# A change to a kernel

A Trainium2 kernel in raw Bass for eight cores. Each change is traced through the code before it is run; then its result is given, and at the end why.

## The inputs

From the reference program:

~~~python
kernel_name = 'mk_flamingo_gated_d2_seqx_r4_2a418d'
~~~

The reference program's inputs, by name, type and shape, before any split over the cores:

~~~text
x: float32 [8, 100, 256]
ctx_768: float32 [8, 361, 192]
mask_BxS2_bk0: bool [8, 361]
g_xattn: float32 [2]
g_ffn: float32 [2]
L0_xattn_Wq: float32 [256, 512]
L0_xattn_Wk: float32 [192, 512]
L0_xattn_Wv: float32 [192, 512]
L0_xattn_Wo: float32 [512, 256]
L0_xattn_bo: float32 [256]
L0_ffn_wf: float32 [256, 256]
L0_ffn_uf: float32 [256, 256]
L0_ffn_bf: float32 [256]
L0_ffn_wi: float32 [256, 256]
L0_ffn_ui: float32 [256, 256]
L0_ffn_bi: float32 [256]
L0_ffn_wc: float32 [256, 256]
L0_ffn_uc: float32 [256, 256]
L0_ffn_bc: float32 [256]
L0_ffn_wo: float32 [256, 256]
L0_ffn_uo: float32 [256, 256]
L0_ffn_bo: float32 [256]
L0_ffn_in_c: float32 [256]
L1_xattn_ln_x_g: float32 [192]
L1_xattn_ln_x_b: float32 [192]
L1_xattn_ln_l_g: float32 [256]
L1_xattn_ln_l_b: float32 [256]
L1_xattn_qn_g: float32 [64]
L1_xattn_kn_g: float32 [64]
L1_xattn_Wq: float32 [256, 256]
L1_xattn_Wkv: float32 [512, 192]
L1_xattn_Wlkv: float32 [512, 256]
L1_xattn_Wo: float32 [256, 256]
L1_xattn_bo: float32 [256]
L1_ffn_router_w: float32 [32, 256]
L1_ffn_router_bias: float32 [32]
L1_ffn_gate_w: float32 [32, 128, 256]
L1_ffn_up_w: float32 [32, 128, 256]
L1_ffn_down_w: float32 [32, 256, 128]
L1_ffn_sgate_w: float32 [512, 256]
L1_ffn_sup_w: float32 [512, 256]
L1_ffn_sdown_w: float32 [256, 512]
~~~

## The kernel

This version passes the check below. Parts that the changes do not touch are left out, as marked.

~~~python
import concourse.bass as bass
from concourse import mybir
from contextlib import ExitStack
NCORES = 8
NB = 8
S = 100
D = 256
KD = D // 128
C = 192
CR = C - 128
L = 361
LE = L + 1
LT = 3
LP = LT * 128
LR = L - 2 * 128
H0 = 8
H1 = 4
DH = 64
I0 = H0 * DH
I1 = H1 * DH
NK1 = LP + S
NE = 32
NSH = 4
GROUP = 4
NGROUPS = (NSH + NE) // GROUP
PART = GROUP * D
EARLY_GROUPS = 2
BIG = 1e30
HEADS0 = NB * H0
LNX_G, LNX_B, LNL_G, LNL_B, QN_G, KN_G, IN_C, BF, BI, BC = 0, 2, 4, 6, 8, 9, 10, 12, 14, 16
NCOLS = 18
WF_, WI_, WC_, OVER_CELL, WO_, UO_ = 0, 1, 2, 3, 6, 7
# ... lines 33 to 39 left out
        for n, (key, kind) in enumerate(seq):
# ... lines 41 to 48 left out
    def bank(self, key):
        return self.banks[self.at[key]]
    def done(self, key):
        return self.at[key] + 1
    def emptied(self, key):
        return self.count[key]
    def before(self, key):
        at = self.at[key]
        same = [n for n in range(at) if self.banks[n] is self.banks[at]]
        return self.left[same[-1]] if same else None
def build(nc, x, consts_in, ctx, ctx_t, mask, rows, w0, wo0, wffn, wlat, wctx, wo1, wrt, wmoe, ident_in, out):
    F = mybir.dt.float32
    R = mybir.dt.float32r
    BF16 = mybir.dt.bfloat16
    ALU = mybir.AluOpType
    ACT = mybir.ActivationFunctionType
    AX = mybir.AxisListType
    with ExitStack() as stack, ExitStack() as early, ExitStack() as late:
        def sb(name, shape, dt=F, where=stack):
            return where.enter_context(nc.sbuf_tensor(name, shape, dt))
        def sem(name):
            return stack.enter_context(nc.semaphore(name))
        ident = sb("ident", [128, 128])
        ROWS = 4 + NE
# ... lines 73 to 77 left out
        unit = sb("unit", [128, 1])
# ... lines 79 to 82 left out
        mask8 = sb("mask8", [1, L], mybir.dt.uint8)
        maskb = sb("maskb", [1, NK1], BF16)
        bob = sb("bob", [S, 2, D])
        X = sb("X", [S, NB, D])
# ... lines 87 to 90 left out
        MV = sb("MV", [S, 4, NB, 2])
        RS = sb("RS", [S, 4, NB])
        P = sb("P", [S, 3, 512])
# ... lines 94 to 99 left out
        WF = sb("WF", [128, 8, KD, D])
# ... lines 101 to 119 left out
        def chunks(ap, k):
            return ap.rearrange("p (k n) -> p k n", k=k)
        w_raw = [sb(f"w_raw{i}", [128, 3 * PART]) for i in range(EARLY_GROUPS)]
        HALF = KD * I0 // 2
        raw_k, raw_v, raw_q = (w_raw[0][:, i * KD * I0:(i + 1) * KD * I0] for i in range(3))
        def half_of(slot, i):
            return chunks(slot[:, i * HALF:(i + 1) * HALF], KD)
        def in_slot1(lo, n, k):
            return chunks(w_raw[1][:, lo:lo + n], k)
# ... lines 129 to 136 left out
        cT = sb("cT", [128, 2, 2, LE], F, early)
        cTs = [sb(n, [128, 2, 2, LE], R, early) for n in ("cTH", "cTL")]
# ... lines 139 to 169 left out
        hid = PTs
        late.close()
        bank = [stack.enter_context(nc.psum_tensor(f"bank{i}", [128, 512], F)) for i in range(8)]
        def part(g, p):
            return w_raw[g][:, p * PART:(p + 1) * PART]
        names = ["ld_x", "ld_xrest", "ld_small", "ld_wv", "ld_wo", "ld_ctok", "ld_l1", "ld_wf", "ld_mask", "stored",
                 "init",
                 "link",
                 "plink",
                 "tanh_g", "whi", "zeroed", "biased", "k_split", "q_split", "wv_split", "wo_split", "ct_split",
                 "st0", "rs0", "xn0", "st1", "rs1", "xn1",
                 "j1", "e1a", "e1v", "h1",
                 "scored", "maxed", "expd", "ptd", "pt_a", "pt_v", "pvd", "normed",
                 "celld", "own_x", "own_t",
                 "cst", "crs", "cnd", "kss", "knd", "mask_set",
                 "hx_done", "thd", "st2", "rs2", "z2d", "ztd", "zt_a", "zt_v", "qkd", "vd", "sqd", "qss", "rqd", "qknd",
                 "qktd", "qt_v", "kt_a", "v_a", "scored1", "maxed1", "expd1", "ptd1", "pt1_a", "pt1_v", "pvd1", "normed1",
                 "otd1", "ot_v", "ot_a", "wod1", "st3", "rs3", "y3d", "ytd", "yt_v", "yt_a",
                 "logd", "lsub", "lexp", "w_done",
                 "gate_d", "up_d", "sild", "hidd", "downd", "summed"]
        sems = {n: sem(n) for n in names}
        (ld_x, ld_xrest, ld_small, ld_wv, ld_wo, ld_ctok, ld_l1, ld_wf, ld_mask, stored, init, link, plink,
         tanh_g, whi, zeroed, biased, k_split, q_split, wv_split, wo_split, ct_split, st0, rs0, xn0, st1, rs1, xn1, j1, e1a, e1v, h1,
         scored, maxed, expd, ptd, pt_a, pt_v, pvd, normed, celld, own_x, own_t, cst, crs, cnd, kss, knd, mask_set,
         hx_done, thd, st2, rs2, z2d, ztd, zt_a, zt_v, qkd, vd, sqd, qss, rqd, qknd, qktd, qt_v, kt_a, v_a,
         scored1, maxed1, expd1, ptd1, pt1_a, pt1_v, pvd1, normed1, otd1, ot_v, ot_a, wod1, st3, rs3, y3d, ytd, yt_v, yt_a,
         logd, lsub, lexp, w_done, gate_d, up_d, sild, hidd, downd, summed) = (sems[n] for n in names)
        ld_ct = [sem("ld_ct0"), sem("ld_ct1")]
        ld_wk = [sem("ld_wk0"), sem("ld_wk1")]
        ld_wq = [sem("ld_wq0"), sem("ld_wq1")]
        ld_we = [sem(f"ld_we{g}") for g in range(NGROUPS)]
        def around0(p, place):
            b, c = divmod(p, H0 // 2)
            n = b + 1
            table = {(0, 0): [("v", b, 2), ("ot", b - 1)], (0, 1): [("k", b, 2), ("q", b, 1), ("gc", b - 2)],
                     (1, 0): [("xt", n), ("wo", b - 1)], (1, 1): [("k", b, 3), ("k", n, 0)],
                     (2, 0): [("v", n, 0), ("x1", b - 1)], (2, 1): [("q", n, 0), ("gf", b - 1)],
                     (3, 0): [("k", n, 1)], (3, 1): [("v", n, 1), ("gi", b - 1)]}
            keys = [key for key in table[c, place] if 0 <= key[1] < NB and (key[0] not in ("xt", "q") or key[1] % 2 == 0)]
            if place == 1 and c and b == 2:
                keys.append(("ct", c - 1))
            if place == 1 and b == NB - 1:
                keys += [[("kv", 0)], [("kv", 1), ("kv", 2)], [], []][c]
            return keys
        BEFORE0 = [("xt", 0), ("k", 0, 0), ("q", 0, 0)]
        FIRST0 = [("k", 0, 1), ("v", 0, 0), ("v", 0, 1)]
        AFTER0 = [("ot", NB - 1), ("gc", NB - 2), ("wo", NB - 1)] + [("kt", i) for i in range(LT)] + [(n, NB - 1) for n in ("x1", "gf", "gi", "gc")]
        def left_by(key):
            if key[0] == "v":
                return "dve" if key[2] == LT - 1 else "act"
            if key[0] in ("wo", "ct"):
                return "dve"
            return "act" if key[0] in ("x1", "gf", "gi", "gc", "kv", "kt") else "both"
        J1 = Jobs([bank[i] for i in (4, 5, 0, 1, 6)], [bank[1], bank[6], bank[0]], [bank[i] for i in (4, 5, 3)],
                  [(key, left_by(key)) for key in BEFORE0 + FIRST0 + [k for p in range(HEADS0 // 2) for i in range(2) for k in around0(p, i)] + AFTER0])
        SBANK = [bank[2], bank[3]]
        AHEAD = len(SBANK)
        SB1 = [bank[2], bank[3], bank[0], bank[1]]
        PB1 = [bank[4], bank[5], bank[6], bank[7]]
        ZT, OT, YT = [bank[3], bank[0]], [bank[3], bank[4]], [bank[1], bank[3]]
        GATE, UP, DOWN = [bank[4], bank[5]], [bank[6], bank[7]], [bank[0], bank[1], bank[2], bank[3]]
        SUMS = 1 + NE
        block = stack.enter_context(nc.Block())
        @block.sync
        def _(sp):
            def load_ct(b):
                s = b % 2
                if b >= 2:
                    sp.wait_ge(ct_split, b - 1)
                sp.dma_start(cT[:, s, :, :], chunks(ctx_t[b], KD)).then_inc(ld_ct[s], 16)
            def load_half(slot, g, i, done):
                sp.dma_start(slot[:, i * HALF:(i + 1) * HALF], w0[g, i]).then_inc(done[i], 16)
            def load_group(g):
                sp.dma_start(w_raw[g][:, :], wmoe[g, :, :]).then_inc(ld_we[g], 16)
# ... lines 244 to 257 left out
            sp.dma_start(X[:, 2:NB, :], chunks(x[:, 2 * D:NB * D], NB - 2)).then_inc(ld_xrest, 16)
            sp.wait_ge(k_split, 2)
            sp.dma_start(raw_k, wo0).then_inc(ld_wo, 16)
            sp.dma_start(WF[:, :, :, :], wffn.rearrange("p (g k n) -> p g k n", g=8, k=KD)).then_inc(ld_wf, 16)
# ... lines 262 to 265 left out
            sp.dma_start(Wrt[:, :, :], chunks(wrt, KD)).then_inc(ld_l1, 16)
            sp.dma_start(mask8[:, :], mask).then_inc(ld_mask, 16)
            load_ct(2)
            sp.wait_ge(q_split, 2)
            sp.wait_ge(wv_split, 1)
            sp.wait_ge(wo_split, 1)
            load_group(0)
            for b in range(3, NB):
                load_ct(b)
            sp.wait_ge(j1, J1.done(("kt", LT - 1)))
            load_group(1)
            sp.wait_ge(pvd, HEADS0)
            sp.wait_ge(j1, J1.done(("wo", NB - 1)))
            for g in range(EARLY_GROUPS, NGROUPS):
                load_group(g)
# ... lines 281 to 284 left out
        def _(pool):
            chain = [0]
            def own_result(ins):
                chain[0] += 1
                ins.then_inc(plink, 1)
                pool.wait_ge(plink, chain[0])
            def power(dst, src, width):
                return pool.tensor_tensor(dst, src, nhalf[0:dst.shape[0], 0:width], ALU.pow)
            pool.memset(nhalf[:, :], -0.5).then_inc(init, 1)
            pool.memset(unit[:, :], 1.0).then_inc(init, 1)
            pool.memset(onesb[:, :], 1.0).then_inc(init, 1)
            pool.memset(twos[:, :], 2.0).then_inc(init, 1)
            def split_ct(b):
                s = b % 2
                pool.wait_ge(ld_ct[s], 16 * (b // 2 + 1))
                pool.wait_ge(ct_split, b)
                if b >= 2:
                    pool.wait_ge(j1, J1.done(("k", b - 2, H0 // 2 - 1)))
                own_result(pool.tensor_tensor(cTs[0][:, s, :, :], cT[:, s, :, :], unit[:, 0:1].unsqueeze(2).broadcast_to([128, 2, LE]), ALU.mult))
                pool.tensor_tensor(cTs[1][:, s, :, :], cT[:, s, :, :], cTs[0][:, s, :, :].bitcast(F), ALU.subtract).then_inc(ct_split, 1)
            pool.wait_ge(init, 4)
            def power0(b):
                pool.wait_ge(st0, b + 1)
                power(RS[:, 0, b:b + 1], MV[:, 0, b, 1:2], 1).then_inc(rs0, 1)
            def power1(b):
                pool.wait_ge(st1, b + 1)
                power(RS[:, 1, b:b + 1], MV[:, 1, b, 1:2], 1).then_inc(rs1, 1)
            def choose(dst, src, b, done):
                width = src.shape[0]
                if b == 0:
                    pool.tensor_scalar(dst, src, ownb[0:width, 0:1], None, ALU.mult).then_inc(done, 1)
                else:
                    n = 1
# ... lines 318 to 322 left out
                    own_result(pool.tensor_scalar(part, src, ownb[0:width, b:b + 1], None, ALU.mult))
                    pool.wait_ge(done, b)
                    pool.tensor_tensor(dst, dst, part, ALU.add).then_inc(done, 1)
                    pool.wait_ge(done, b + 1)
            def choose_x(b):
                pool.wait_ge(e1v, J1.emptied(("wo", b))[1])
                choose(Xo[:, :], X[:, b, :], b, own_x)
            def choose_t(b):
                pool.wait_ge(e1a, J1.emptied(("x1", b))[1])
                choose(xT2o[:, :, :], xT2[:, b % 2, :, :], b, own_t)
            power0(0)
            power0(1)
            pool.wait_ge(whi, 3)
            pool.tensor_tensor(Wq0L[:, :, 0:256], half_of(raw_q, 0), W0H[:, 2, :, 0:256].bitcast(F), ALU.subtract).then_inc(q_split, 1)
            pool.wait_ge(whi, 4)
            src = chunks(raw_v, KD)
            own_result(pool.tensor_tensor(Wkv0L[:, 1, :], src[:, 0, :], W0H[:, 1, 0, :].bitcast(F), ALU.subtract))
            pool.tensor_tensor(W0H[CR:128, 1, 1, :], src[CR:128, 1, :], W0H[CR:128, 1, 1, :].bitcast(F), ALU.subtract).then_inc(wv_split, 1)
            pool.wait_ge(whi, 6)
            pool.tensor_tensor(Wq0L[:, :, 256:512], half_of(raw_q, 1), W0H[:, 2, :, 256:512].bitcast(F), ALU.subtract).then_inc(q_split, 1)
            split_ct(1)
            pool.wait_ge(ld_wo, 16)
            wide = raw_k
            halves = [t[:, :, :].rearrange("p k n -> p (k n)") for t in Wo0]
            own_result(pool.tensor_tensor(halves[0], wide, unit[:, 0:1].broadcast_to(list(wide.shape)), ALU.mult))
            pool.tensor_tensor(halves[1], wide, halves[0].bitcast(F), ALU.subtract).then_inc(wo_split, 1)
            pool.wait_ge(ld_small, 16 * 4)
            pool.wait_ge(ld_mask, 16)
            pool.memset(maskb[:, L:LP], -BIG).then_inc(mask_set, 1)
            pool.memset(maskb[:, LP:NK1], 0.0).then_inc(mask_set, 1)
            pool.tensor_scalar(maskb[:, 0:L], mask8[:, :], BIG, -BIG, ALU.mult, ALU.add).then_inc(mask_set, 1)
            for b in range(NB):
                ahead = b % 2 == 0 and b + 2 < NB
                if ahead:
                    power0(b + 2)
                if b:
                    power1(b - 1)
                if b == 1:
                    pool.wait_ge(cst, 1)
                    power(rstdc[:, :], mvc[:, :, 1], LT).then_inc(crs, 1)
                if b + 2 < NB:
                    split_ct(b + 2)
                if ahead:
                    power0(b + 3)
                if b:
                    choose_x(b - 1)
                    choose_t(b - 1)
                if b == NB - 1:
                    pool.wait_ge(kss, 1)
                    own_result(power(rk[:, :], ssk[:, :], LT * H1))
                    view = kraw.rearrange("p t (h d) -> p t h d", d=DH)
                    for i in range(LT):
                        pool.tensor_tensor(view[:, i, :, :], view[:, i, :, :],
                                           rk[:, i * H1:(i + 1) * H1].unsqueeze(2).broadcast_to([128, H1, DH]), ALU.mult).then_inc(knd, 1)
            power1(NB - 1)
            choose_x(NB - 1)
            choose_t(NB - 1)
# ... lines 380 to 386 left out
        def _(pe):
            E1 = {"act": e1a, "dve": e1v}
            def empty(key):
                before = J1.before(key)
                if before:
                    pe.wait_ge(E1[before[0]], before[1])
            def emptied(key):
                eng, n = J1.emptied(key)
                pe.wait_ge(E1[eng], n)
            def product(dst, w, v, start, stop):
                pe.matmul(dst, w[0], v[0], start=start, stop=False)
                pe.matmul(dst, w[0], v[1], start=False, stop=False)
                return pe.matmul(dst, w[1], v[0], start=False, stop=stop)
            def pt_wait(g):
                pe.wait_ge(pt_v if g % 2 else pt_a, g // 2 + 1)
            def turn(g):
                pe.wait_ge(expd, g + 1)
                if g >= 2:
                    pt_wait(g - 2)
                for i in range(LT):
                    m = pe.transpose(bank[4 + g % 2][:, i * S:(i + 1) * S], P[:, g % 3, i * 128:(i + 1) * 128], ident[0:S, 0:S])
                m.then_inc(ptd, 1)
            def values0(g):
                b, h = divmod(g, H0)
                if h == 0:
                    for i in range(LT):
                        emptied(("v", b, i))
                pt_wait(g)
                if h == 0 and b:
                    pe.wait_ge(normed, b)
                for i, k in enumerate((128, 128, LR)):
                    m = pe.matmul(bank[7][0:S, h * DH:(h + 1) * DH], PTs[0:k, g % 2, i * S:(i + 1) * S],
                                  v0[0:k, b % 2, i, h * DH:(h + 1) * DH], start=i == 0, stop=i == LT - 1)
                m.then_inc(pvd, 1)
# ... lines 421 to 436 left out
            def turn_rows(dst, src, n):
                for k in range(n):
                    m = pe.transpose(dst[:, k * S:(k + 1) * S], src[:, k * 128:(k + 1) * 128], ident[0:S, 0:S])
                return m
            def gates_of_cell(key):
                name, b = key
                g, dst = {"gf": WF_, "gi": WI_, "gc": WC_}[name], J1.bank(key)
                for i in range(KD):
                    for k in range(KD):
                        pe.matmul(dst[:, i * S:(i + 1) * S], WF[:, OVER_CELL + g, k, i * 128:(i + 1) * 128], cell2[:, b % 2, k, :],
                                  start=i == 0 and k == 0, stop=False)
            def gates_of_x(dst, b, g):
                for i in range(KD):
                    for k in range(KD):
                        m = pe.matmul(dst[:, i * S:(i + 1) * S], WF[:, g, k, i * 128:(i + 1) * 128], xT2[:, b % 2, k, :],
                                      start=False, stop=i == k == KD - 1)
                return m
            def gates(dst, b, g):
                if b == NB - 1:
                    return gates_of_x(dst, b, g)
                for i in range(KD):
                    part = dst[:, i * S:(i + 1) * S]
                    for k in range(KD):
                        pe.matmul(part, WF[:, g, k, i * 128:(i + 1) * 128], xT2[:, b % 2, k, :], start=k == 0, stop=False)
                    for k in range(KD):
                        m = pe.matmul(part, WF[:, OVER_CELL + g, k, i * 128:(i + 1) * 128], cell2[:, b % 2, k, :], start=False, stop=k == KD - 1)
                return m
            def beside(key):
# ... lines 465 to 467 left out
                if name == "xt":
                    if b == 0:
                        pe.wait_ge(ld_x, 32)
                    pe.wait_ge(xn0, b + 2)
                    for k in range(KD):
                        for i in range(2):
                            m = pe.transpose(dst[:, (k * 2 + i) * S:(k * 2 + i + 1) * S], XN0[:, i, k * 128:(k + 1) * 128], ident[0:S, 0:S])
                elif name == "x1":
                    pe.wait_ge(xn1, b + 1)
                    m = turn_rows(dst, XN1[:, b % 2, :], KD)
                elif name == "k":
                    c = key[2]
                    pe.wait_ge(ct_split, b + 1)
                    if b == 0:
                        pe.wait_ge(k_split, 1 + c // 2)
                    cols = slice(c * 128, (c + 1) * 128)
                    cH, cL = (t[:, b % 2, :, :] for t in cTs)
                    product(dst[:, 0:LE], [W0H[:, 0, 0, cols], Wkv0L[:, 0, cols]], [cH[:, 0, :], cL[:, 0, :]], True, False)
                    pe.matmul(dst[:, 0:LE], W0H[:, 0, 1, cols], cH[:, 1, :], start=False, stop=False)
                    m = pe.matmul(dst[:, 0:LE], W0H[:, 0, 1, cols], cL[:, 1, :], start=False, stop=True)
                elif name == "v":
                    i = key[2]
                    n = min(128, L - i * 128)
                    if b == 0:
                        pe.wait_ge(wv_split, 1)
                    cH, cL = (t[:, b % 2, :, i * 128:i * 128 + n] for t in cTs)
                    product(dst[0:n, :], [cH[:, 0, :], cL[:, 0, :]], [W0H[:, 1, 0, :], Wkv0L[:, 1, :]], True, False)
                    pe.matmul(dst[0:n, :], cH[:, 1, :], W0H[:, 1, 1, :], start=False, stop=False)
                    m = pe.matmul(dst[0:n, :], cL[:, 1, :], W0H[:, 1, 1, :], start=False, stop=True)
                elif name == "q":
                    if b == 0:
                        pe.wait_ge(q_split, 1 + key[2])
                    emptied(("xt", b))
                    for i in range(2):
                        c = key[2] * 2 + i
# ... lines 503 to 508 left out
                elif name == "wo":
                    if b == 0:
                        pe.wait_ge(wo_split, 1)
                    emptied(("ot", b))
                    for c in range(4):
# ... lines 514 to 539 left out
            def keep_busy(n):
                for i in range(n):
                    pe.matmul(bank[3][0:S, :], P[:, 0, 0:S], P[:, 1, :], start=True, stop=True)
# ... lines 543 to 565 left out
            def keep_warm(n, free):
                for i in range(n):
                    pe.matmul(free[0:S, :], ident[:, 0:S], WF[:, 0, :, :], start=True, stop=True)
# ... lines 569 to 588 left out
            def turn_to(dsts, src):
                for k, dst in enumerate(dsts):
                    m = pe.transpose(dst[:, 0:S], src[:, k * 128:(k + 1) * 128], ident[0:S, 0:S])
                return m
# ... lines 593 to 646 left out
            def gate_up(g):
                pe.wait_ge(ld_we[g], 16)
                for p, (dst, ready, left) in enumerate(((GATE[g % 2], gate_d, sild), (UP[g % 2], up_d, hidd))):
                    w = part(g, p)
                    if g >= 2:
                        pe.wait_ge(left, g - 1)
                    for e in range(GROUP):
                        for k in range(KD):
                            at = (k * GROUP + e) * 128
                            m = pe.matmul(dst[:, e * S:(e + 1) * S], w[:, at:at + 128], yT[:, k, :], start=k == 0, stop=k == KD - 1)
                    m.then_inc(ready, 1)
            def down(g):
                w = part(g, 2)
                pe.wait_ge(hidd, g + 1)
                for e in range(GROUP):
                    if g:
                        pe.wait_ge(summed, 1 if g == 1 else 1 + (g - 2) * GROUP + e + 1)
                    dst = DOWN[e if g else 0]
                    m = pe.matmul(dst[0:S, 0:D], hid[:, g % 2, e * S:(e + 1) * S], w[:, e * D:(e + 1) * D],
                                  start=g > 0 or e == 0, stop=g > 0 or e == GROUP - 1)
                    if g or e == GROUP - 1:
                        m.then_inc(downd, 1)
# ... lines 669 to 677 left out
        def _(act):
            def job(key):
                act.wait_ge(j1, J1.done(key))
            def copy(dst, src, scale=1.0):
                return act.activation(dst, src, ACT.Copy, scale=scale)
            def high(dst, src):
                act.activation(dst, src, ACT.Copy).then_inc(whi, 1)
            def high_half(g, slot, i, loaded):
                act.wait_ge(loaded[i], 16)
                high(W0H[:, g, :, i * 256:(i + 1) * 256], half_of(slot, i))
            act.wait_ge(ld_ct[0], 16)
            high(cTs[0][:, 0, :, :], cT[:, 0, :, :])
            high_half(0, raw_k, 0, ld_wk)
            high_half(2, raw_q, 0, ld_wq)
            def exps(g):
                act.wait_ge(maxed, g + 1)
                if g >= 3:
                    act.wait_ge(ptd, g - 2)
                act.activation(P[:, g % 3, 0:L], SBANK[g % AHEAD][0:S, 0:L], ACT.Exp, bias=nmax[:, g:g + 1],
                               accum_out=esum[:, g:g + 1]).then_inc(expd, 1)
            def turned(g):
                act.wait_ge(ptd, g + 1)
                if g >= 2:
                    act.wait_ge(pvd, g - 1)
                copy(PTs[:, g % 2, 0:LT * S], bank[4 + g % 2][:, 0:LT * S]).then_inc(pt_a, 1)
            def beside(key):
                name, b = key[0:2]
                s = b % 2
                src = J1.bank(key)
                if left_by(key) == "dve":
                    return
                job(key)
                if name == "xt":
                    copy(xnT0[0][:, :, :], chunks(src[:, 0:4 * S], KD)).then_inc(h1, 1)
                elif name == "x1":
                    if b >= 2:
                        act.wait_ge(own_t, b - 1)
                    copy(xT2[:, s, :, :], chunks(src[:, 0:KD * S], KD), 2.0).then_inc(e1a, 1)
                elif name == "k":
                    if key[2] == 0 and b >= 2:
                        act.wait_ge(scored, H0 * (b - 1))
                    copy(kT0[0][:, s, key[2], :], src[:, 0:LE]).then_inc(h1, 1)
                elif name == "v":
                    if key[2] == 0 and b >= 2:
                        act.wait_ge(pvd, H0 * (b - 1))
                    copy(v0[:, s, key[2], :], src[:, :]).then_inc(e1a, 1)
                elif name == "q":
                    i = key[2] * 2
                    copy(qT0[0][:, b // 2 % 2, i:i + 2, :], chunks(src[:, 0:4 * S], 2), DH ** -0.5).then_inc(h1, 1)
                elif name == "ot":
                    copy(oTh[:, s, :, :], chunks(src[:, 0:4 * S], 4)).then_inc(h1, 1)
                elif name == "gf":
                    if b == 0:
                        act.wait_ge(biased, 1)
                    for i in range(KD):
                        m = act.activation(gate_fi[:, i, :], src[:, i * S:(i + 1) * S], ACT.Tanh, bias=half_bias[:, i:i + 1], scale=0.25)
                    m.then_inc(e1a, 1)
                elif name == "gi":
                    for i in range(KD):
                        m = act.activation(gate_fi[:, KD + i, :], src[:, i * S:(i + 1) * S], ACT.Tanh, bias=half_bias[:, KD + i:KD + i + 1], scale=0.25)
                    m.then_inc(e1a, 1)
                elif name == "gc":
                    for i in range(KD):
                        m = act.activation(gate_c[:, i, :], src[:, i * S:(i + 1) * S], ACT.Tanh, bias=colv[:, BC + i:BC + i + 1], scale=0.5)
                    m.then_inc(e1a, 1)
                elif name == "kv":
                    copy(kraw[:, b, :], src[:, 0:I1])
                    act.activation(ksq[:, b, :], src[:, 0:I1], ACT.Square)
                    copy(V1[:, b, :], src[:, I1:2 * I1]).then_inc(e1a, 1)
                elif name == "kt":
                    copy(kT1[:, :, b * 128:(b + 1) * 128], chunks(src[:, 0:D], KD)).then_inc(e1a, 1)
            for key in BEFORE0:
                if key == ("q", 0, 0):
# ... lines 751 to 754 left out
            for g in range(AHEAD):
                exps(g)
            for key in FIRST0:
                beside(key)
            high_half(0, raw_k, 1, ld_wk)
            high_half(2, raw_q, 1, ld_wq)
            act.wait_ge(ld_small, 16 * 4)
            act.activation(gains[:, :], rowb[:, 0:4], ACT.Tanh).then_inc(tanh_g, 1)
            for p in range(HEADS0 // 2):
                turned(2 * p)
                for key in around0(p, 0):
                    beside(key)
                if p + 1 < HEADS0 // 2:
                    exps(2 * p + 2)
                    exps(2 * p + 3)
                for key in around0(p, 1):
                    beside(key)
            for key in AFTER0:
                beside(key)
            act.wait_ge(hx_done, 1)
            act.activation(th[:, :], bank[2][0:S, 0:D], ACT.Tanh, scale=0.5).then_inc(thd, 1)
            act.wait_ge(ztd, 1)
            act.activation(zT[:, 1, :], ZT[1][:, 0:S], ACT.Identity, bias=colv[:, LNL_B + 1:LNL_B + 2],
                           scale=colv[:, LNL_G + 1:LNL_G + 2]).then_inc(zt_a, 1)
            act.wait_ge(qkd, 1)
            act.activation(sqs, bank[4][0:S, :], ACT.Square).then_inc(sqd, 1)
            act.wait_ge(vd, 1)
            copy(V1[0:S, LT, :], bank[5][0:S, 0:I1]).then_inc(v_a, 1)
            act.wait_ge(qktd, 1)
            copy(kT1[:, :, LP:NK1], chunks(bank[7][:, 0:KD * S], KD)).then_inc(kt_a, 1)
            for h in range(H1):
                g = HEADS0 + h
                act.wait_ge(maxed1, h + 1)
                act.activation(P1[h][:, 0:NK1], SB1[h][0:S, 0:NK1], ACT.Exp, bias=nmax[:, g:g + 1], accum_out=esum[:, g:g + 1]).then_inc(expd1, 1)
            for h in (0, 2):
                act.wait_ge(ptd1, h + 1)
                copy(PT1[h], PB1[h][:, 0:4 * S]).then_inc(pt1_a, 1)
            act.wait_ge(otd1, 1)
            copy(o1T[:, 1, :], OT[1][:, 0:S]).then_inc(ot_a, 1)
            act.wait_ge(ytd, 1)
            copy(yT[:, 1, :], YT[1][:, 0:S]).then_inc(yt_a, 1)
            act.wait_ge(lsub, 1)
            act.activation(logit[:, :], logit[:, :], ACT.Exp).then_inc(lexp, 1)
            def gated(g):
                act.wait_ge(gate_d, g + 1)
                if g >= 2:
                    act.wait_ge(hidd, g - 1)
                act.activation(sil[:, g % 2, :], GATE[g % 2][:, 0:GROUP * S], ACT.Silu).then_inc(sild, 1)
# ... lines 803 to 805 left out
        def _(dve):
            chain = [0]
            def own_result(ins):
                chain[0] += 1
                ins.then_inc(link, 1)
                dve.wait_ge(link, chain[0])
            def job(key):
                dve.wait_ge(j1, J1.done(key))
            def stats(src, p, b, done):
                mv = MV[:, p, b, :]
                own_result(dve.bn_stats(bn[:, :], src))
                own_result(dve.bn_aggr(mv, bn[:, :]))
                if p == 2:
                    dve.tensor_scalar(mv[:, 1:2], mv[:, 1:2], 1.0 + 1e-5, 1e-10, ALU.mult, ALU.add).then_inc(done, 1)
                else:
                    dve.tensor_scalar(mv[:, 1:2], mv[:, 1:2], 1e-5, None, ALU.add).then_inc(done, 1)
            def standardise(dst, src, p, b):
                return dve.tensor_scalar(dst, src, MV[:, p, b, 0:1], RS[:, p, b:b + 1], ALU.subtract, ALU.mult)
            def low(key, dst, src, hi):
                dve.wait_ge(h1, J1.high[key])
                return dve.tensor_tensor(dst, src, hi.bitcast(F), ALU.subtract)
            def low_part(dst, src, hi, n, done):
                dve.wait_ge(whi, n)
                dve.tensor_tensor(dst, src, hi.bitcast(F), ALU.subtract).then_inc(done, 1)
            dve.memset(P[:, :, :], 0.0).then_inc(zeroed, 1)
            def low_half_k(i, n):
                cols = slice(i * 256, (i + 1) * 256)
                src = half_of(raw_k, i)
                dve.wait_ge(whi, n)
                dve.tensor_tensor(Wkv0L[:, 0, cols], src[:, 0, :], W0H[:, 0, 0, cols].bitcast(F), ALU.subtract)
                dve.tensor_tensor(W0H[CR:128, 0, 1, cols], src[CR:128, 1, :], W0H[CR:128, 0, 1, cols].bitcast(F), ALU.subtract).then_inc(k_split, 1)
            def low_half_q(i, n):
                cols = slice(i * 256, (i + 1) * 256)
                low_part(Wq0L[:, :, cols], half_of(raw_q, i), W0H[:, 2, :, cols], n, q_split)
            def put_bias(b):
                dve.wait_ge(xn0, b + 1)
                own_result(dve.tensor_tensor(X[:, b, :], X[:, b, :], bob[:, 0, :], ALU.add))
            def maximum(g):
                dve.wait_ge(scored, g + 1)
                dve.tensor_reduce(nmax[:, g:g + 1], SBANK[g % AHEAD][0:S, 0:L], AX.X, ALU.max, negate=True).then_inc(maxed, 1)
            def turned(g):
                dve.wait_ge(ptd, g + 1)
                if g >= 2:
                    dve.wait_ge(pvd, g - 1)
                dve.tensor_copy(PTs[:, g % 2, 0:LT * S], bank[4 + g % 2][:, 0:LT * S]).then_inc(pt_v, 1)
            def normalise(b):
                g0 = b * H0
                dve.wait_ge(expd, g0 + H0)
                own_result(dve.reciprocal(esum[:, g0:g0 + H0], esum[:, g0:g0 + H0]))
                dve.wait_ge(pvd, g0 + H0)
                dve.tensor_tensor(osb[:, b % 2, :].rearrange("p (h d) -> p h d", d=DH), bank[7][0:S, :].rearrange("p (h d) -> p h d", d=DH),
                                  esum[:, g0:g0 + H0].unsqueeze(2).broadcast_to([S, H0, DH]), ALU.mult).then_inc(normed, 1)
            def beside(key):
                name, b = key[0:2]
                s = b % 2
                src = J1.bank(key)
                if left_by(key) == "act":
                    return
                if name == "xt":
                    low(key, xnT0[1][:, :, :], chunks(src[:, 0:4 * S], KD), xnT0[0][:, :, :]).then_inc(e1v, 1)
                elif name == "k":
                    c = key[2]
                    low(key, kT0[1][:, s, c, :], src[:, 0:LE], kT0[0][:, s, c, :]).then_inc(e1v, 1)
                elif name == "v":
                    job(key)
                    dve.tensor_copy(v0[0:LR, s, LT - 1, :], src[0:LR, :]).then_inc(e1v, 1)
                elif name == "q":
                    i = key[2] * 2
                    dve.wait_ge(h1, J1.high[key])
                    dve.scalar_tensor_tensor(out=qT0[1][:, b // 2 % 2, i:i + 2, :].rearrange("p k n -> p (k n)"), in0=src[:, 0:4 * S],
                                             scalar=DH ** -0.5, in1=qT0[0][:, b // 2 % 2, i:i + 2, :].bitcast(F).rearrange("p k n -> p (k n)"),
                                             op0=ALU.mult, op1=ALU.subtract).then_inc(e1v, 1)
                elif name == "ot":
                    low(key, oTl[:, s, :, :], chunks(src[:, 0:4 * S], 4), oTh[:, s, :, :]).then_inc(e1v, 1)
                elif name == "wo":
                    job(key)
                    dve.scalar_tensor_tensor(out=X[:, b, :], in0=src[0:S, 0:D], scalar=gains[0:S, 0:1], in1=X[:, b, :],
                                             op0=ALU.mult, op1=ALU.add).then_inc(e1v, 1)
                    dve.wait_ge(e1v, J1.emptied(key)[1])
                elif name == "ct":
                    job(key)
                    for k, r in ((0, 128), (1, CR)):
                        m = dve.tensor_scalar(cval[0:r, k, b * 128:(b + 1) * 128], src[0:r, k * 128:(k + 1) * 128],
                                              colv[0:r, LNX_G + k:LNX_G + k + 1], colv[0:r, LNX_B + k:LNX_B + k + 1], ALU.mult, ALU.add)
                    m.then_inc(e1v, 1)
            def new_cell(t):
                s = t % 2
                dve.wait_ge(e1a, J1.emptied(("gc", t))[1])
                dve.wait_ge(celld, t + 1)
                dve.scalar_tensor_tensor(out=kept[:, :, :], in0=gate_fi[:, 0:KD, :], scalar=1.0, in1=cell2[:, s, :, :], op0=ALU.add, op1=ALU.mult)
                own_result(dve.scalar_tensor_tensor(out=entered[:, :, :], in0=gate_fi[:, KD:2 * KD, :], scalar=1.0, in1=gate_c[:, :, :],
                                                    op0=ALU.add, op1=ALU.mult))
                dve.scalar_tensor_tensor(out=cell2[:, 1 - s, :, :], in0=kept[:, :, :], scalar=0.5, in1=entered[:, :, :],
                                         op0=ALU.mult, op1=ALU.add).then_inc(celld, 1)
            def x1_norm(b):
                dve.wait_ge(rs1, b + 1)
                standardise(XN1[:, b % 2, :], X[:, b, :], 1, b).then_inc(xn1, 1)
            dve.wait_ge(ld_x, 32)
            for b in range(2):
                stats(X[:, b, :], 0, b, st0)
            for b in range(2):
                dve.wait_ge(rs0, b + 1)
                standardise(XN0[:, b, :], X[:, b, :], 0, b).then_inc(xn0, 1)
            low_part(cTs[1][:, 0, :, :], cT[:, 0, :, :], cTs[0][:, 0, :, :], 1, ct_split)
            low_half_k(0, 2)
            for key in BEFORE0:
                beside(key)
            for g in range(AHEAD):
                maximum(g)
            for key in FIRST0:
                beside(key)
            low_half_k(1, 5)
            for p in range(HEADS0 // 2):
                b, c = divmod(p, H0 // 2)
                ahead = b % 2 == 0 and b + 2 < NB
                turned(2 * p + 1)
                for key in around0(p, 0):
                    beside(key)
                if p + 1 < HEADS0 // 2:
                    maximum(2 * p + 2)
                    maximum(2 * p + 3)
                if c == 3:
                    normalise(b)
                if c == 1 and b:
                    stats(X[:, b - 1, :], 1, b - 1, st1)
                for key in around0(p, 1):
                    beside(key)
                if c == 1 and b == 0:
                    dve.wait_ge(tanh_g, 1)
                    dve.tensor_scalar(half_bias[:, :], colv[:, BF:BF + 4], 0.5, None, ALU.mult).then_inc(biased, 1)
                    dve.tensor_scalar(qk_gain[:, :], colv[:, QN_G:QN_G + 1], colv[:, KN_G:KN_G + 1], DH ** -0.5, ALU.mult, ALU.mult)
                    dve.tensor_scalar(cell2[:, 0, :, :], colv[:, IN_C:IN_C + KD].unsqueeze(2).broadcast_to([128, KD, S]), 2.0, None, ALU.mult).then_inc(celld, 1)
                    dve.tensor_scalar(bob[:, 1, :], bob[:, 1, :], gains[0:S, 1:2], None, ALU.mult)
                    own_result(dve.tensor_scalar(bob[:, 0, :], bob[:, 0, :], gains[0:S, 0:1], None, ALU.mult))
                if c == 2 and b == 0:
                    put_bias(0)
                    put_bias(1)
                if c == 0 and b == 1:
# ... lines 944 to 949 left out
                    own_result(m)
                    dve.tensor_scalar(mvc[:, :, 1], mvc[:, :, 1], 1e-5, None, ALU.add).then_inc(cst, 1)
                if c == 0 and b == 2:
                    dve.wait_ge(crs, 1)
                    for i in range(LT):
                        m = dve.tensor_scalar(ctok[:, i, :], ctok[:, i, :], mvc[:, i, 0:1], rstdc[:, i:i + 1], ALU.subtract, ALU.mult)
                    m.then_inc(cnd, 1)
                if c == 2 and b == NB - 1:
                    dve.wait_ge(e1a, J1.emptied(("kv", LT - 1))[1])
                    own_result(dve.tensor_reduce(ssk[:, :], ksq.rearrange("p t (h d) -> p t h d", d=DH), AX.X, ALU.add))
                    dve.tensor_scalar(ssk[:, :], ssk[:, :], 1.0 / DH, 1e-16, ALU.mult, ALU.max).then_inc(kss, 1)
                if c == 1 and b:
                    x1_norm(b - 1)
                if c == 1 and b >= 2:
                    new_cell(b - 2)
                if c in (0, 2) and ahead:
                    n = b + 2 + c // 2
                    dve.wait_ge(ld_xrest, 16)
                    stats(X[:, n, :], 0, n, st0)
                if c >= 2 and ahead:
                    n = b + c
                    dve.wait_ge(rs0, n + 1)
                    standardise(XN0[:, n % 2, :], X[:, n, :], 0, n).then_inc(xn0, 1)
                    put_bias(n)
            for key in AFTER0:
                if key == ("wo", NB - 1):
                    new_cell(NB - 2)
                if key == ("x1", NB - 1):
                    stats(X[:, NB - 1, :], 1, NB - 1, st1)
                    x1_norm(NB - 1)
                beside(key)
            new_cell(NB - 1)
            dve.wait_ge(own_x, NB)
            dve.wait_ge(thd, 1)
# ... lines 984 to 990 left out
            dve.wait_ge(ztd, 1)
            dve.tensor_scalar(zT[:, 0, :], ZT[0][:, 0:S], colv[:, LNL_G:LNL_G + 1], colv[:, LNL_B:LNL_B + 1], ALU.mult, ALU.add).then_inc(zt_v, 1)
            heads = dict(d=DH)
            dve.wait_ge(sqd, 1)
# ... lines 995 to 998 left out
            dve.tensor_tensor(qkn.rearrange("p (h d) -> p h d", **heads), bank[4][0:S, :].rearrange("p (h d) -> p h d", **heads),
                              rq[:, :].unsqueeze(2).broadcast_to([S, 2 * H1, DH]), ALU.mult).then_inc(qknd, 1)
            dve.wait_ge(qktd, 1)
            dve.tensor_scalar(qT1[:, :, :], chunks(bank[6][:, 0:KD * S], KD), qk_gain[:, 0:1], None, ALU.mult).then_inc(qt_v, 1)
            for h in range(H1):
                g = HEADS0 + h
                dve.wait_ge(scored1, h + 1)
                dve.tensor_reduce(nmax[:, g:g + 1], SB1[h][0:S, 0:NK1], AX.X, ALU.max, negate=True).then_inc(maxed1, 1)
            for h in (1, 3):
                dve.wait_ge(ptd1, h + 1)
# ... lines 1009 to 1023 left out
            def hidden(g):
                dve.wait_ge(sild, g + 1)
                dve.wait_ge(up_d, g + 1)
                if g >= 2:
                    dve.wait_ge(downd, 1 + (g - 2) * GROUP)
                dve.tensor_tensor(hid[:, g % 2, :], UP[g % 2][:, 0:GROUP * S], sil[:, g % 2, :], ALU.mult).then_inc(hidd, 1)
            def add_shared():
                dve.wait_ge(downd, 1)
                dve.scalar_tensor_tensor(out=Xo[:, :], in0=DOWN[0][0:S, 0:D], scalar=gains[0:S, 3:4], in1=Xo[:, :],
                                         op0=ALU.mult, op1=ALU.add).then_inc(summed, 1)
            def add_expert(r):
                dve.wait_ge(downd, 1 + r + 1)
                dve.wait_ge(summed, 1 + r)
                dve.scalar_tensor_tensor(out=Xo[:, :], in0=DOWN[r % GROUP][0:S, 0:D], scalar=w_tok[:, r:r + 1], in1=Xo[:, :],
                                         op0=ALU.mult, op1=ALU.add).then_inc(summed, 1)
# ... lines 1039 to 1065 left out
def kernel(**inputs):
# ... lines 1067 to 1070 left out
    def pad(v):
        return np.concatenate([v, np.zeros(128 * KD - v.shape[0], v.dtype)]).reshape(KD, 128)
    def twice(w):
        return np.concatenate([w, w[128:]])
    def by_group(w):
        return w.reshape(NGROUPS, GROUP, 128, KD, 128).transpose(0, 4, 3, 1, 2).reshape(NGROUPS, 128, PART)
# ... lines 1077 to 1080 left out
    cols = np.concatenate([pad(a["L1_xattn_ln_x_g"]), pad(a["L1_xattn_ln_x_b"]), pad(a["L1_xattn_ln_l_g"]), pad(a["L1_xattn_ln_l_b"]),
                           np.tile(a["L1_xattn_qn_g"], 2)[None], np.tile(a["L1_xattn_kn_g"], 2)[None], pad(a["L0_ffn_in_c"]),
                           pad(a["L0_ffn_bf"]), pad(a["L0_ffn_bi"]), pad(a["L0_ffn_bc"])])
    def by_partition(w):
        return w.reshape(-1, 128, w.shape[1]).transpose(1, 0, 2).reshape(128, -1)
    def halves(w):
        return np.stack([by_partition(w[:, i * 256:(i + 1) * 256]) for i in range(2)])
    def for_all(v):
        return np.repeat(v[None, :], 128, 0)
# ... lines 1090 to 1113 left out
    aps = {k[3:]: nc.dram_tensor(k, v.shape, mybir.dt.from_np(v.dtype), kind="ExternalInput").ap() for k, v in feeds[0].items()}
    out = nc.dram_tensor("out_0", (S, D), mybir.dt.float32, kind="ExternalOutput").ap()
# ... lines 1116 to 1119 left out
~~~

## The check

Each version is built for the chip and then run in the instruction-level simulator with its race detector on. The run must end, and the outputs must be finite and agree with the reference within bounds. A version can fail by a data race, a semaphore race, a deadlock, NaN or inf, wrong values, a read of memory that it has not written, or a refusal by the build. The simulator fills memory that was never written with NaN and refuses most reads of bytes that still belong to an earlier tile.

## Change 1, to the kernel above

~~~diff
--- before.py
+++ after.py
@@ -176,7 +176,7 @@
                  "init",
                  "link",
                  "plink",
-                 "tanh_g", "whi", "zeroed", "biased", "k_split", "q_split", "wv_split", "wo_split", "ct_split",
+                 "tanh_g", "whi", "zeroed", "biased", "k_split", "q_split", "wv_split", "wo_split", "ct_high", "ct_split",
                  "st0", "rs0", "xn0", "st1", "rs1", "xn1",
                  "j1", "e1a", "e1v", "h1",
                  "scored", "maxed", "expd", "ptd", "pt_a", "pt_v", "pvd", "normed",
@@ -189,7 +189,7 @@
                  "gate_d", "up_d", "sild", "hidd", "downd", "summed"]
         sems = {n: sem(n) for n in names}
         (ld_x, ld_xrest, ld_small, ld_wv, ld_wo, ld_ctok, ld_l1, ld_wf, ld_mask, stored, init, link, plink,
-         tanh_g, whi, zeroed, biased, k_split, q_split, wv_split, wo_split, ct_split, st0, rs0, xn0, st1, rs1, xn1, j1, e1a, e1v, h1,
+         tanh_g, whi, zeroed, biased, k_split, q_split, wv_split, wo_split, ct_high, ct_split, st0, rs0, xn0, st1, rs1, xn1, j1, e1a, e1v, h1,
          scored, maxed, expd, ptd, pt_a, pt_v, pvd, normed, celld, own_x, own_t, cst, crs, cnd, kss, knd, mask_set,
          hx_done, thd, st2, rs2, z2d, ztd, zt_a, zt_v, qkd, vd, sqd, qss, rqd, qknd, qktd, qt_v, kt_a, v_a,
          scored1, maxed1, expd1, ptd1, pt1_a, pt1_v, pvd1, normed1, otd1, ot_v, ot_a, wod1, st3, rs3, y3d, ytd, yt_v, yt_a,
@@ -201,11 +201,13 @@
         def around0(p, place):
             b, c = divmod(p, H0 // 2)
             n = b + 1
-            table = {(0, 0): [("v", b, 2), ("ot", b - 1)], (0, 1): [("k", b, 2), ("q", b, 1), ("gc", b - 2)],
-                     (1, 0): [("xt", n), ("wo", b - 1)], (1, 1): [("k", b, 3), ("k", n, 0)],
-                     (2, 0): [("v", n, 0), ("x1", b - 1)], (2, 1): [("q", n, 0), ("gf", b - 1)],
-                     (3, 0): [("k", n, 1)], (3, 1): [("v", n, 1), ("gi", b - 1)]}
-            keys = [key for key in table[c, place] if 0 <= key[1] < NB and (key[0] not in ("xt", "q") or key[1] % 2 == 0)]
+            first = [[("v", b, 2), ("ot", b - 1)], [("xt", n), ("wo", b - 1)], [("v", n, 0), ("x1", b - 1)], [("k", n, 1)]]
+            if b % 2 == 0:
+                second = [[("k", b, 2), ("q", b, 1)], [("k", b, 3), ("gc", b - 2)], [("k", n, 0), ("gf", b - 1)]]
+            else:
+                second = [[("k", b, 2), ("gc", b - 2)], [("k", b, 3), ("k", n, 0)], [("q", n, 0), ("gf", b - 1)]]
+            second.append([("v", n, 1), ("gi", b - 1)])
+            keys = [key for key in (second if place else first)[c] if 0 <= key[1] < NB and (key[0] not in ("xt", "q") or key[1] % 2 == 0)]
             if place == 1 and c and b == 2:
                 keys.append(("ct", c - 1))
             if place == 1 and b == NB - 1:
@@ -294,14 +296,11 @@
             pool.memset(unit[:, :], 1.0).then_inc(init, 1)
             pool.memset(onesb[:, :], 1.0).then_inc(init, 1)
             pool.memset(twos[:, :], 2.0).then_inc(init, 1)
-            def split_ct(b):
-                s = b % 2
-                pool.wait_ge(ld_ct[s], 16 * (b // 2 + 1))
-                pool.wait_ge(ct_split, b)
-                if b >= 2:
-                    pool.wait_ge(j1, J1.done(("k", b - 2, H0 // 2 - 1)))
-                own_result(pool.tensor_tensor(cTs[0][:, s, :, :], cT[:, s, :, :], unit[:, 0:1].unsqueeze(2).broadcast_to([128, 2, LE]), ALU.mult))
-                pool.tensor_tensor(cTs[1][:, s, :, :], cT[:, s, :, :], cTs[0][:, s, :, :].bitcast(F), ALU.subtract).then_inc(ct_split, 1)
+            def split_ct1():
+                pool.wait_ge(ld_ct[1], 16)
+                pool.wait_ge(ct_split, 1)
+                own_result(pool.tensor_tensor(cTs[0][:, 1, :, :], cT[:, 1, :, :], unit[:, 0:1].unsqueeze(2).broadcast_to([128, 2, LE]), ALU.mult))
+                pool.tensor_tensor(cTs[1][:, 1, :, :], cT[:, 1, :, :], cTs[0][:, 1, :, :].bitcast(F), ALU.subtract).then_inc(ct_split, 1)
             pool.wait_ge(init, 4)
             def power0(b):
                 pool.wait_ge(st0, b + 1)
@@ -340,33 +339,32 @@
             pool.tensor_tensor(W0H[CR:128, 1, 1, :], src[CR:128, 1, :], W0H[CR:128, 1, 1, :].bitcast(F), ALU.subtract).then_inc(wv_split, 1)
             pool.wait_ge(whi, 6)
             pool.tensor_tensor(Wq0L[:, :, 256:512], half_of(raw_q, 1), W0H[:, 2, :, 256:512].bitcast(F), ALU.subtract).then_inc(q_split, 1)
-            split_ct(1)
+            split_ct1()
             pool.wait_ge(ld_wo, 16)
             wide = raw_k
             halves = [t[:, :, :].rearrange("p k n -> p (k n)") for t in Wo0]
             own_result(pool.tensor_tensor(halves[0], wide, unit[:, 0:1].broadcast_to(list(wide.shape)), ALU.mult))
             pool.tensor_tensor(halves[1], wide, halves[0].bitcast(F), ALU.subtract).then_inc(wo_split, 1)
             pool.wait_ge(ld_small, 16 * 4)
-            pool.wait_ge(ld_mask, 16)
-            pool.memset(maskb[:, L:LP], -BIG).then_inc(mask_set, 1)
-            pool.memset(maskb[:, LP:NK1], 0.0).then_inc(mask_set, 1)
-            pool.tensor_scalar(maskb[:, 0:L], mask8[:, :], BIG, -BIG, ALU.mult, ALU.add).then_inc(mask_set, 1)
             for b in range(NB):
                 ahead = b % 2 == 0 and b + 2 < NB
+                if b:
+                    power1(b - 1)
                 if ahead:
                     power0(b + 2)
-                if b:
-                    power1(b - 1)
                 if b == 1:
                     pool.wait_ge(cst, 1)
                     power(rstdc[:, :], mvc[:, :, 1], LT).then_inc(crs, 1)
-                if b + 2 < NB:
-                    split_ct(b + 2)
                 if ahead:
                     power0(b + 3)
                 if b:
                     choose_x(b - 1)
                     choose_t(b - 1)
+                if b == 2:
+                    pool.wait_ge(ld_mask, 16)
+                    pool.memset(maskb[:, L:LP], -BIG).then_inc(mask_set, 1)
+                    pool.memset(maskb[:, LP:NK1], 0.0).then_inc(mask_set, 1)
+                    pool.tensor_scalar(maskb[:, 0:L], mask8[:, :], BIG, -BIG, ALU.mult, ALU.add).then_inc(mask_set, 1)
                 if b == NB - 1:
                     pool.wait_ge(kss, 1)
                     own_result(power(rk[:, :], ssk[:, :], LT * H1))
@@ -490,6 +488,8 @@
                     n = min(128, L - i * 128)
                     if b == 0:
                         pe.wait_ge(wv_split, 1)
+                    if i == 0:
+                        pe.wait_ge(ct_split, b + 1)
                     cH, cL = (t[:, b % 2, :, i * 128:i * 128 + n] for t in cTs)
                     product(dst[0:n, :], [cH[:, 0, :], cL[:, 0, :]], [W0H[:, 1, 0, :], Wkv0L[:, 1, :]], True, False)
                     pe.matmul(dst[0:n, :], cH[:, 1, :], W0H[:, 1, 1, :], start=False, stop=False)
@@ -685,6 +685,11 @@
             def high_half(g, slot, i, loaded):
                 act.wait_ge(loaded[i], 16)
                 high(W0H[:, g, :, i * 256:(i + 1) * 256], half_of(slot, i))
+            def high_ct(b):
+                s = b % 2
+                act.wait_ge(ld_ct[s], 16 * (b // 2 + 1))
+                act.wait_ge(j1, J1.done(("k", b - 2, H0 // 2 - 1)))
+                copy(cTs[0][:, s, :, :], cT[:, s, :, :]).then_inc(ct_high, 1)
             act.wait_ge(ld_ct[0], 16)
             high(cTs[0][:, 0, :, :], cT[:, 0, :, :])
             high_half(0, raw_k, 0, ld_wk)
@@ -761,6 +766,7 @@
             act.wait_ge(ld_small, 16 * 4)
             act.activation(gains[:, :], rowb[:, 0:4], ACT.Tanh).then_inc(tanh_g, 1)
             for p in range(HEADS0 // 2):
+                b, c = divmod(p, H0 // 2)
                 turned(2 * p)
                 for key in around0(p, 0):
                     beside(key)
@@ -769,6 +775,8 @@
                     exps(2 * p + 3)
                 for key in around0(p, 1):
                     beside(key)
+                if c == 2 and b + 2 < NB:
+                    high_ct(b + 2)
             for key in AFTER0:
                 beside(key)
             act.wait_ge(hx_done, 1)
@@ -837,6 +845,11 @@
             def low_half_q(i, n):
                 cols = slice(i * 256, (i + 1) * 256)
                 low_part(Wq0L[:, :, cols], half_of(raw_q, i), W0H[:, 2, :, cols], n, q_split)
+            def low_ct(b):
+                s = b % 2
+                dve.wait_ge(ct_high, b - 1)
+                dve.wait_ge(ct_split, b)
+                dve.tensor_tensor(cTs[1][:, s, :, :], cT[:, s, :, :], cTs[0][:, s, :, :].bitcast(F), ALU.subtract).then_inc(ct_split, 1)
             def put_bias(b):
                 dve.wait_ge(xn0, b + 1)
                 own_result(dve.tensor_tensor(X[:, b, :], X[:, b, :], bob[:, 0, :], ALU.add))
@@ -919,6 +932,8 @@
                 b, c = divmod(p, H0 // 2)
                 ahead = b % 2 == 0 and b + 2 < NB
                 turned(2 * p + 1)
+                if c == 2 and b >= 2:
+                    new_cell(b - 2)
                 for key in around0(p, 0):
                     beside(key)
                 if p + 1 < HEADS0 // 2:
@@ -928,8 +943,10 @@
                     normalise(b)
                 if c == 1 and b:
                     stats(X[:, b - 1, :], 1, b - 1, st1)
-                for key in around0(p, 1):
+                for i, key in enumerate(around0(p, 1)):
                     beside(key)
+                    if c == 1 and b and i == 0:
+                        x1_norm(b - 1)
                 if c == 1 and b == 0:
                     dve.wait_ge(tanh_g, 1)
                     dve.tensor_scalar(half_bias[:, :], colv[:, BF:BF + 4], 0.5, None, ALU.mult).then_inc(biased, 1)
@@ -958,12 +975,8 @@
                     dve.wait_ge(e1a, J1.emptied(("kv", LT - 1))[1])
                     own_result(dve.tensor_reduce(ssk[:, :], ksq.rearrange("p t (h d) -> p t h d", d=DH), AX.X, ALU.add))
                     dve.tensor_scalar(ssk[:, :], ssk[:, :], 1.0 / DH, 1e-16, ALU.mult, ALU.max).then_inc(kss, 1)
-                if c == 1 and b:
-                    x1_norm(b - 1)
-                if c == 1 and b >= 2:
-                    new_cell(b - 2)
-                if c in (0, 2) and ahead:
-                    n = b + 2 + c // 2
+                if c in (1, 2) and ahead:
+                    n = b + 1 + c
                     dve.wait_ge(ld_xrest, 16)
                     stats(X[:, n, :], 0, n, st0)
                 if c >= 2 and ahead:
@@ -971,6 +984,8 @@
                     dve.wait_ge(rs0, n + 1)
                     standardise(XN0[:, n % 2, :], X[:, n, :], 0, n).then_inc(xn0, 1)
                     put_bias(n)
+                if c == 3 and b + 2 < NB:
+                    low_ct(b + 2)
             for key in AFTER0:
                 if key == ("wo", NB - 1):
                     new_cell(NB - 2)
~~~

### Trace

1. The hunks in order.
 - `ct_high` is added to the name list and to the unpacking, at the same place in both.
 - `around0` is rewritten: `gc` goes to c=1 for even b, and `("k", n, 0)` goes to c=2 for even b. This alters the J1 sequence and its PSUM banks.
 - Pool: `split_ct` shrinks to `split_ct1`, the mask work moves to b == 2, and `power1` precedes `power0(b + 2)`.
 - PE: a `ct_split` wait is added to `v` with i == 0.
 - ACT: `high_ct(b + 2)` at c == 2 writes `cTs[0]`.
 - DVE: `low_ct(b + 2)` at c == 3 writes `cTs[1]`; `new_cell` goes to the start of c == 2; `x1_norm` goes after the first job of c == 1; layer-0 `stats` go from c = 0, 2 to c = 1, 2.

2. The J1 sequence. For b=0 the second places hold k(0,2), q(0,1); k(0,3); k(1,0); v(1,1). For b=1 they hold k(1,2); k(1,3), k(2,0); q(2,0), gf(0); v(2,1), gi(0). For b=2 they hold k(2,2), q(2,1); k(2,3), gc(0), ct 0; k(3,0), gf(1), ct 1; v(3,1), gi(1), ct 2. For b=7, n=8 is filtered out, leaving k(7,2), gc(5), kv 0; k(7,3), kv 1, kv 2; gf(6); gi(6). Every earlier key still occurs once: gc(0..5) in the loop, gc(6) and gc(7) in AFTER0. J1 and the printed ACT and DVE loops all call the same `around0`, so the `e1a`, `e1v` and `h1` counts follow one order. Bank choice sits partly in the unseen `__init__`; `before` derives the bank-release wait from whatever banks it gives.

3. Is k(n,0) still ready in time at c=2 for even b? ACT's `exps(2 * p + 2)` and `exps(2 * p + 3)` at c=3 concern heads 0 and 1 of n, so their kT0 chunk 0 is due there. The job sits at place 1 of c=2, one trip earlier. The exact place of the score in the PE loop is left out, but q(n,0) already sits at that place for odd b, in both versions.

4. First new write: `copy(cTs[0][:, s, :, :], cT[:, s, :, :])` on ACT. For b=2, slot 0, it waits `ld_ct[0] >= 32` and `j1 >= done(("k", 0, 3))`. Readers of the slot's old contents are k(0,0..3) and v(0,0..2) on PE, and DVE's first low part. v(0,2) sits at (0,0) and k(0,3) at (1,1), the last of them in sequence, and the skill says matmuls complete in program order. DVE's read precedes `ct_split` 1, which PE waits for. For b=3, slot 1, Pool's write and read lie before `ct_split` 2, which v(1,0) and k(1,0) wait for. The last trip, b=7, waits for k(5,3) at c=1 of block 5 and runs at c=2. Operand kinds match the existing `high(cTs[0]...)`.

5. Second new write: `low_ct(b)` waits `ct_high >= b - 1`. b=2 needs 1, the first increment; b=7 needs 6, the sixth. The old low part's PE readers lie behind ACT's j1 wait, so the `ct_high` chain covers them too. It also waits `ct_split >= b`, so increments run DVE 1, Pool 2 (after waiting for 1), DVE 3 to 8. Can two increments meet one wait in either order? No: each is held behind its predecessor's value.

6. The reload of cT: `sp.wait_ge(ct_split, b - 1)`. `load_ct(4)` needs 3, which `low_ct(2)` gives after ACT's read (through `ct_high`) and its own read. Both readers are therefore finished. `ld_ct` increments are likewise separated, each load coming after the previous load's waiters.

7. Readers of the new split. For even b, v(n,0) at (2,0) now precedes k(n,0). Would it read cTs before it is split? `if i == 0: pe.wait_ge(ct_split, b + 1)` stops that: v(1,0) waits for 2, v(3,0) for 4. v(n,1) and v(n,2) follow on the same queue. For n=3, `low_ct(3)` runs at block 1, c=3, before block 2, c=2. For n=2, k(2,0) at block 1, c=1 needs 3, from block 0, c=3. No split is asked for earlier than it is issued.

8. Can the ACT wait for a load close a cycle? At block 0, c=2 ACT needs `load_ct(2)`. SP reaches it after `k_split` 2, which `low_half_k(1, 5)` gives before the loop; a few SP lines there are left out. `load_ct(3)` needs q_split 2, wv_split and wo_split, all from Pool before its loop and fed by `whi` 6 from ACT before its loop. Later loads need only earlier `ct_split` values. On the printed waits there is no cycle.

9. Pool against DVE. In block 2 DVE at c=1 does stats for x1(1), k(2,3), then `x1_norm(1)` waiting `rs1 >= 2`, and only later stats of X[4]. Had Pool asked for `st0 >= 5` first, both would stop. The changed order has `power1(1)` first, needing `st1 >= 2`, then `power0(4)`. At c=2 DVE does stats(5), then waits `rs0 >= 5` from `power0(4)`; at c=3 it waits `rs0 >= 6` from `power0(5)`, which Pool runs before `choose_x`. In block 0, stats(2) and stats(3) at c=1 and c=2 serve `power0(2)` and `power0(3)` equally. In block 1 `power1(0)` is met at c=1, and `cst` was given at c=0. `choose_t(b - 1)` then waits for x1(b-1) at c=2, which needs `xn1` from c=1. This chain runs forward, so it closes.

10. `x1_norm` in its new place. `i == 0` is always reached, since k(b,3) exists for every b. XN1's older reader x1(b-3) is earlier in j1 than wo(b-1), whose `job` DVE waited for. X[b-1] was completed by the `e1v` wait inside wo. MV is covered by `rs1`, which Pool raises after `st1`.

11. `new_cell(b - 2)` at the start of c=2 waits for `e1a` of gc(b-2), issued at c=1 (even) or c=0 (odd). Next, gf(b-1) at (2,1) overwrites `gate_fi`; does it wait for the cell? It reads cell b-1, which `new_cell` produces under `celld`; the PE wait itself is in left-out `beside` lines. DVE issues the cell before any c=2 job, so PE waiting there cannot hold it up. The cell2 slot being written was last read on PE by gc(b-3), one block earlier, and gc(b-2)'s completion covers that read. At the end b=7 gives `new_cell(5)`; AFTER0 gives 6, then 7.

12. xT2: x1(b-1) overwrites the slot of b-3, whose gc ran in block b-1 and was emptied by ACT; `own_t >= b - 2` covers Pool. gc(b-2) at c=1 reads the other slot, so the later gc leaves this alone.

13. XN0: standardise(b+2) and (b+3) stay at c = 2, 3, before xt(b+2) in block b+1. The stats tile `bn` is protected by `own_result`. kT0 and v0 keep their `scored` and `pvd` waits.

14. The mask. `maskb` has NK1 columns, the layer-1 key width, and `ld_mask` moves with it. Its consumer's wait is in left-out lines; `mask_set` still reaches 3 in Pool block 2, whose own waits step 9 shows being met. One extra semaphore fits within the 256 the skill states for the core, of which some are reserved, given the list's length.

15. No failing path was followed to its end. The riskiest new access is ACT overwriting `cTs[0]` while PE may still read it; `act.wait_ge(j1, J1.done(("k", b - 2, H0 // 2 - 1)))` closes it, and for the new read by v the line is `pe.wait_ge(ct_split, b + 1)`. The residual risk is a deadlock through unseen PE or SP lines. The forecast is a pass.

Verdict before the run: it passes the check (chance of passing: 87 in 100).

### Result

The version passed the check. It also gave the right result on a Trainium2 chip.

## Why change 1 passed

A near version failed with a data race:

~~~text
RaceCondition: Single-core race (core 0)
READ(cTH) without proper synchronization with prior op WRITE(cTH) which is Pool instruction #16, but this READ is only synchronized with Pool instructions through #15.
Prior Instruction I-127 :  PL TensorTensor wait:S[ct_split]>=1 out=[dt.float32r@cTH_set+724:[[1448, 128], [1, 724]]] in=[dt.float32@cT_set+724:[[1448, 128], [1, 724]], dt.float32@unit_set:[[1, 128], [0, 2], [0, 362]]] op=AluOpType.mult  update:S[plink]++1
[cut]
~~~

From that version to this one:

~~~diff
--- before.py
+++ after.py
@@ -489,4 +489,6 @@
                     if b == 0:
                         pe.wait_ge(wv_split, 1)
+                    if i == 0:
+                        pe.wait_ge(ct_split, b + 1)
                     cH, cL = (t[:, b % 2, :, i * 128:i * 128 + n] for t in cTs)
                     product(dst[0:n, :], [cH[:, 0, :], cL[:, 0, :]], [W0H[:, 1, 0, :], Wkv0L[:, 1, :]], True, False)
~~~

The most fragile place is the rewritten `around0`. In the earlier kernel `("k", n, 0)` sat at second place of c=1, ahead of `("v", n, 0)` at first place of c=2, so k's `pe.wait_ge(ct_split, b + 1)` also covered v on the same PE queue. For even b the new table puts k(n,0) at second place of c=2, so v(n,0) becomes the first reader of the split of n. The added lines `if i == 0:` and `pe.wait_ge(ct_split, b + 1)` restore the wait; v(n,1) and v(n,2) follow behind it.

The near version lacks exactly those lines. Its message names a Pool TensorTensor with `wait:S[ct_split]>=1` writing `cTH_set+724`. 724 is 2 × 362, slot 1, so this is the first operation of `split_ct1`. The cut message does not print the reader, but the two versions differ only in v's wait, and v(1,0) in block 0, c=2, is the only v job on slot 1 that comes before k(1,0) and its wait; with the lines it waits for `ct_split` 2. The rule, from the message, is that a read must be synchronised with the write it follows; program order on PE orders nothing on Pool.

For odd b, k(n,0) still leads, so the wait repeats one already made. The remaining handovers hold through `ct_high`, the `j1` wait in `high_ct` and the chained `ct_split` waits.

The trace in hindsight. The forecast was right. Step 7 decided it: v(1,0) comes before k(1,0) and the added wait asks for `ct_split` 2, which is the very read the near version left bare. Step 15 ranked the ACT overwrite of `cTs[0]` first and the v read beside it; the near run bears on the second.

Steps 2, 3, 8, 11 and 14 leaned partly on left-out lines: bank choice, the score order, some SP lines, the cell wait in PE's `beside`, and the consumer of the mask. The pass settles the doubts about deadlock and the late mask in the simulator; the correct chip run is separate evidence for the chip.

To carry over. When a job table is reordered, find which job becomes the first reader of each buffer another engine writes, for both parities of the loop, and check that this job carries the wait formerly made by the job ahead of it.
